# A change to a kernel

A Trainium2 kernel in raw Bass. Each change is traced through the code before it is run; then its result is given, and at the end why.

## The inputs

From the reference program:

~~~python
kernel_name = 'mk_lm_tower_d1_tok_ids256_r4_4ba8a2'
~~~

The reference program's inputs, by name, type and shape:

~~~text
x: int32 [4, 512]
fside_BS_continuous_positions: float32 [4, 512]
L0_tok_emb: float32 [64, 64]
L0_tok_locality_shapes: float32 [64, 4]
L0_tok_w1: float32 [128, 64, 7]
L0_tok_b1: float32 [128]
L0_tok_w2: float32 [64, 128, 5]
L0_tok_b2: float32 [64]
L0_tok_w3: float32 [1, 64, 3]
L0_tok_b3: float32 [1]
L0_tok_multiscale_widths: float32 [4]
L0_tok_scale_weights: float32 [4]
L0_attn_f_in_proj_w: float32 [256, 64]
L0_attn_f_in_proj_b: float32 [256]
L0_attn_f_x_proj_w: float32 [384, 128]
L0_attn_f_x_proj_b: float32 [384]
L0_attn_f_dt_bias: float32 [128]
L0_attn_f_A_log: float32 [128, 16]
L0_attn_f_D_skip: float32 [128]
L0_attn_f_out_proj_w: float32 [64, 128]
L0_attn_f_out_proj_b: float32 [64]
L0_attn_b_in_proj_w: float32 [256, 64]
L0_attn_b_in_proj_b: float32 [256]
L0_attn_b_x_proj_w: float32 [384, 128]
L0_attn_b_x_proj_b: float32 [384]
L0_attn_b_dt_bias: float32 [128]
L0_attn_b_A_log: float32 [128, 16]
L0_attn_b_D_skip: float32 [128]
L0_attn_b_out_proj_w: float32 [64, 128]
L0_attn_b_out_proj_b: float32 [64]
L0_attn_norm_w: float32 [64]
L0_attn_norm_b: float32 [64]
L0_attn_conv_w: float32 [64, 1, 3]
L0_attn_conv_b: float32 [64]
L0_ffn_attention_mask: float32 [8, 1, 1, 1024]
L0_ffn_wr: float32 [64, 1]
L0_ffn_br: float32 [1]
L0_ffn_w1: float32 [64, 256]
L0_ffn_b1: float32 [256]
L0_ffn_w2: float32 [256, 64]
L0_ffn_b2: float32 [64]
~~~

## The kernel

This version passes the check below. Parts that the changes do not touch are left out, as marked.

~~~python
from contextlib import ExitStack
import numpy as np
import concourse.bass as bass
from concourse import mybir
ALU = mybir.AluOpType
ACT = mybir.ActivationFunctionType
F32 = mybir.dt.float32
BF16 = mybir.dt.bfloat16
I32 = mybir.dt.int32
BATCH, SEQ, D = 4, 512, 64
VOCAB = 64
HID = 128
K1, K2, K3 = 7, 5, 3
KD = 3
SCALES = 4
ST = SEQ // 128
TILES = BATCH * ST
DI, HEADS, P_DIM, N_DIM = 128, 8, 16, 16
G = 4
PL = P_DIM // G
FF = 256
CAP = SEQ // 2 - 1
UNITS = 2 * BATCH
# ... lines 24 to 38 stand in the diff
    at, out = 0, {}
    for name, n in parts:
        out[name] = (at, at + n)
        at += n
    return out, at
W128, W128_N = columns(
    [("tok_w1", PAIRS * HID), ("embloc", D + 4), ("tok_w2", K2 * D), ("tok_b1", 1), ("b3", 1), ("widths", SCALES), ("sw", SCALES), ("br", 1),
     ("ffn_w2", 2 * D), ("ffn_b1", 2)]
    + [(f"{d}_{n}", k) for d in "fb" for n, k in
       (("xp_dt", DI), ("xp_B", DI), ("xp_C", DI), ("in_bx", 1), ("in_bz", 1), ("xp_bdt", 1), ("dt_bias", 1),
        ("xp_bB", 1), ("xp_bC", 1), ("D_skip", 1), ("A_log", P_DIM), ("out_w", D))])
W64, W64_N = columns(
# ... lines 51 to 56 stand in the diff
def make_plan():
    plan = {}
    def add(u, slot, name, v):
        plan.setdefault((u, slot), []).append((name, v))
    def steps(v, u, s, *which):
        for k, n in which:
            add(u, s + k, n, v)
    ln1 = ((0, "ln1_center"), (1, "ln1_square"), (2, "ln1_var"), (3, "ln1_rstd"), (4, "ln1_out"))
    front_in = ((0, "in_proj_x"), (1, "in_proj_z"))
# ... lines 66 to 72 left out
           (6, "ffn_rank_sum"), (7, "ffn_mask"), (8, "ffn_up"), (9, "ffn_gelu"), (10, "ffn_down"), (11, "ffn_out"))
    last_ffn = ((0, "ffn_route"), (1, "ffn_route_copy"), (2, "ffn_col"), (3, "ffn_col_copy"), (3, "ffn_up"),
                (3, "ffn_rank"), (4, "ffn_gelu"), (5, "ffn_rank_sum"), (6, "ffn_down"), (6, "ffn_mask"), (7, "ffn_out"))
# ... lines 76 to 83 stand in the diff
        if v >= 1:
            steps(v - 1, v, 5, *(post_f if v - 1 < BATCH else post_b))
        if v + 2 < BATCH:
# ... lines 87 to 93 left out
        if v - 2 >= BATCH:
            steps(v - 2, v, 4, *ffn)
        if v + 2 < UNITS:
            steps(v + 2, v, 14, *front_in)
# ... lines 98 to 107 stand in the diff
                "conv": ["cv"], "ffn_route": ["w"], "ffn_col": ["wc"], "ffn_rank_sum": ["rank"],
                "ffn_up": ["up0", "up1"], "ffn_down": ["y"]}
def number_fills():
    out, k = {}, 0
    for slot in SLOTS:
# ... lines 113 to 118 left out
def build(nc, ids, w64, w128, pos, const, out):
    with ExitStack() as ctx:
        def sb(name, shape, dt=F32):
            return ctx.enter_context(nc.sbuf_tensor(name, shape, dt))
        def sem(name):
            return ctx.enter_context(nc.semaphore(name))
        bank = [ctx.enter_context(nc.psum_tensor(f"bank{i}", [128, 512], F32)) for i in range(8)]
        gathered, ctx_logit, conv_ps, field_ps = bank[0:3], bank[3], bank[4:8], bank[0:2]
        dt_rep, dx_rep, y_ps, shared = bank[0:2], bank[2:4], bank[4:6], bank[6:8]
        ids_sb = sb("ids_sb", [128, BATCH, SEQ], I32)
        w64_sb = sb("w64_sb", [64, W64_N])
        w128_sb = sb("w128_sb", [128, W128_N])
        const_sb = sb("const_sb", [128, C128_N])
        pos_sb = sb("pos_sb", [128, BATCH, SEQ])
        def w64c(name, k=None):
            a, b = W64[name]
            return w64_sb[:, a:b] if k is None else w64_sb[:, a + k:a + k + 1]
        def w128c(name, k=None):
            a, b = W128[name]
            return w128_sb[:, a:b] if k is None else w128_sb[:, a + k:a + k + 1]
        def constc(name):
            a, b = C128[name]
            return const_sb[:, a:b]
        tok_w2 = w128c("tok_w2").rearrange("c (k o) -> c k o", k=K2)
        sel = constc("sel").rearrange("r (l n) -> r l n", l=PL)
        ssum = constc("ssum").rearrange("r (l n) -> r l n", l=PL)
# ... lines 145 to 155 stand in the diff
        inv_w = sb("inv_w", [128, TILES, SCALES])
        neg_half = sb("neg_half", [128, TILES, SCALES])
        amp_exp = sb("amp_exp", [128, TILES])
# ... lines 159 to 162 left out
        neg_b3 = sb("neg_b3", [128, 1])
        ctx_exp = sb("ctx_exp", [128, TILES])
# ... lines 165 to 167 left out
        amps = sb("amps", [128, TILES, SCALES, D])
        hid1 = sb("hid1", [HID, BATCH, SEQ + K2 - 1])
        hid2 = amps[0:D, :, :, :].rearrange("p j s e -> p (j s e)")[:, 0:BATCH * (SEQ + K3 - 1)].rearrange(
            "p (b t) -> p b t", b=BATCH)
        xd = sb("xd", [128, RX, SEQ])
        xd2 = sb("xd2", [128, 2, SEQ])
        nearest = sb("nearest", [128, SCALES, SEQ])
        turn = sb("turn", [128, RT, SCALES, SEQ])
        env = sb("env", [128, RE, SCALES, SEQ])
# ... lines 177 to 183 stand in the diff
        s_pad = sem("s_pad")
        s_gather = sem("s_gather")
        s_ampexp = sem("s_ampexp")
        s_param = sem("s_param")
# ... lines 188 to 192 left out
        s_conv3 = sem("s_conv3")
        s_negb3 = sem("s_negb3")
        s_ctxexp = sem("s_ctxexp")
        s_amps = sem("s_amps")
        s_xd = sem("s_xd")
        s_xd2 = sem("s_xd2")
        s_turn = sem("s_turn")
        s_env = sem("s_env")
        s_sin = sem("s_sin")
        s_wave = sem("s_wave")
        s_field = sem("s_field")
        s_fielddone = sem("s_fielddone")
        s_h1 = sem("s_h1")
# ... lines 206 to 215 left out
        S = {n: sem("s_" + n) for n in names}
        s_stack = [sem(f"s_stack{g}") for g in range(G)]
# ... lines 218 to 221 left out
        s_drive = sem("s_drive")
        s_state = sem("s_state")
        s_hc = sem("s_hc")
        s_ysum = sem("s_ysum")
        arena = [turn[:, i, :, :].rearrange("p s t -> p (s t)") for i in range(RT)]
# ... lines 227 to 261 stand in the diff
        out_bc = sb("out_bc", [D, 1])
        diag = sb("diag", [D, KD, D])
        neg_A = sb("neg_A", [128, 2, P_DIM])
        dt_b = sb("dt_b", [128, 2])
# ... lines 266 to 278 stand in the diff
                    if v >= 1:
                        sp_.wait_ge(s_dtrep, P_DIM * (v - 1) + PL * (g + 1))
                        sp_.wait_ge(s_dxrep, P_DIM * (v - 1) + PL * (g + 1))
# ... lines 282 to 284 left out
            for b in range(BATCH):
                sp_.wait_ge(S["out"], b + 1)
                sp_.dma_start(out[:, b, :], ffin[:, b % 2, :]).then_inc(s_outdma[b % 2], 16)
# ... lines 288 to 290 left out
        def _(pe):
            mm = nc.tensor.matmul
# ... lines 293 to 308 left out
            def conv2(b):
                pe.wait_ge(s_hid1, b + 1)
                for k in range(K2):
                    last = mm(conv_ps[b][0:D, :], tok_w2[:, k, :], hid1[:, b, k:k + SEQ], start=k == 0, stop=k == K2 - 1)
                last.then_inc(s_conv2, 1)
            def conv3(b):
                if b == 0:
                    pe.wait_ge(s_load[1], 16)
                    pe.wait_ge(s_load[3], 16)
                    mm(ctx_logit[0:D, TILES:TILES + 1], centering, w64c("f_out_b"), start=True, stop=True)
                pe.wait_ge(s_hid2, b + 1)
                for t in range(ST):
                    for k in range(K3):
                        last = mm(ctx_logit[:, b * ST + t:b * ST + t + 1],
                                  hid2[:, b, t * 128 + k:t * 128 + k + 128], w64c("w3", k),
                                  start=k == 0, stop=k == K3 - 1)
                last.then_inc(s_conv3, 1)
# ... lines 326 to 344 stand in the diff
                    pe.wait_ge(s_evac[k % 2], k // 2)
                for i, (lhsT, rhs) in enumerate(pairs):
                    last = mm(shared[k % 2][0:rows, 0:rhs.shape[-1]], lhsT, rhs, start=i == 0, stop=i == len(pairs) - 1)
                last.then_inc(s_fill[k % 2], 1)
            def small(name, v):
                d, b = divmod(v, BATCH)
                D_ = "fb"[d]
                if name == "ln1_center":
                    fill("m1", v, D, [(centering, h1[:, b, :])])
                elif name == "conv":
                    pe.wait_ge(S["diag"], 1)
# ... lines 356 to 362 stand in the diff
                        x = xn[:, b, 1:SEQ + 1]
                    else:
                        pe.wait_ge(S["y1n"], b + 1)
# ... lines 366 to 376 left out
                    fill("C", v, 128, [(w128c(D_ + "_xp_C"), xi[:, v % 3, :])])
                elif name == "out_proj":
                    pe.wait_ge(S["gate"], v + 1)
# ... lines 380 to 392 stand in the diff
                elif name == "ffn_col":
                    evacuated(pe, "w", v)
                    k = FILL["wc", v]
                    pe.wait_ge(s_evac[k % 2], k // 2)
                    for t in range(ST):
                        last = nc.tensor.transpose(shared[k % 2][:, t:t + 1], wrow[0:1, 0, t * 128:(t + 1) * 128], constc("one")[0:1, :])
                    last.then_inc(s_fill[k % 2], 1)
                elif name == "ffn_rank_sum":
# ... lines 401 to 403 left out
                    for t in range(ST):
                        mm(shared[k % 2][0:D, :], ones_bf[:, :], bits[t], start=t == 0, stop=False, skip_group_check=True)
                        last = mm(shared[k % 2][0:D, t * 128:(t + 1) * 128], ones_bf[:, :], tie[:, t, :], start=False,
# ... lines 407 to 416 left out
            def replicate(q, c):
                v, p = divmod(c, P_DIM)
                g, l = divmod(p, PL)
# ... lines 420 to 425 stand in the diff
            def sum_n(c):
                v, p = divmod(c, P_DIM)
                g, l = divmod(p, PL)
                if p == 0 and v >= 2:
                    pe.wait_ge(S["gate"], v - 1)
# ... lines 431 to 437 stand in the diff
                    c = u * P_DIM + s
                    if c == 0:
# ... lines 440 to 453 left out
        def _(ve):
            v_ = nc.vector
            chain = [0]
            def link(ins):
                chain[0] += 1
                ins.then_inc(s_dve, 1)
                ve.wait_ge(s_dve, chain[0])
# ... lines 461 to 465 left out
            v_.memset(hid2[:, :, 0:1], 0.0)
            v_.memset(hid2[:, :, SEQ + 1:SEQ + 2], 0.0)
# ... lines 468 to 474 stand in the diff
            v_.tensor_tensor(first_split[:, 2, :], first_rest[:, 0, :], first_split[:, 1, :], ALU.subtract).then_inc(s_first, 1)
            ve.wait_ge(s_load[0], 16)
            ve.wait_ge(s_load[3], 16)
            ve.wait_ge(s_pad, 1)
# ... lines 479 to 483 left out
            for k in range(3):
                n = min(6, TILES - 6 * k)
# ... lines 486 to 497 stand in the diff
            link(v_.tensor_scalar(width[:, :, :], width[:, :, :], 1e-5, None, ALU.add))
            link(v_.reciprocal(inv_w[:, :, :], width[:, :, :]))
            v_.scalar_tensor_tensor(neg_half[:, :, :], inv_w[:, :, :], -0.5, inv_w[:, :, :], ALU.mult, ALU.mult).then_inc(s_param, 1)
            v_.tensor_scalar(neg_b3[:, :], w128c("b3"), -1.0, None, ALU.mult).then_inc(s_negb3, 1)
            for d in range(2):
                last = v_.tensor_tensor(dt_b[:, d:d + 1], w128c("fb"[d] + "_xp_bdt"), w128c("fb"[d] + "_dt_bias"), ALU.add)
            last.then_inc(S["bias"], 1)
            link(v_.tensor_tensor(sw2[:, :], w128c("sw"), w128c("sw"), ALU.mult))
            ve.wait_ge(s_ampexp, 1)
# ... lines 507 to 513 stand in the diff
                link(v_.reciprocal(ctx_sig[:, :], ctx_den[:, :]))
                link(v_.tensor_tensor(ctx_w[:, :, :], over_scales(ctx_sig[:, :]), scale_w[:, :, :], ALU.mult))
                for b in range(BATCH):
# ... lines 517 to 553 stand in the diff
                return shared[k % 2], s_evac[k % 2]
            def small(name, v):
# ... lines 556 to 561 stand in the diff
                elif name == "dt_out":
                    ve.wait_ge(S["sp_parts"], v + 1)
                    if v:
                        ve.wait_ge(S["rest2"], 2 * v)
                        for g in range(G):
                            ve.wait_ge(s_stack[g], 16 * SPLITS * v)
                    link(v_.tensor_tensor(sp2[:, 0, :], sp[:, 2, :], sp2[:, 0, :], ALU.subtract))
                    v_.tensor_tensor(dt[:, 0, :], sp2[:, 0, :], sp[:, 1, :], ALU.add).then_inc(S["dt"], 1)
                elif name == "dtx_out":
                    ve.wait_ge(S["dt"], v + 1)
                    v_.tensor_tensor(dtx[:, 0, :], dt[:, 0, :], xi[:, v % 3, :], ALU.mult).then_inc(S["dtx"], 1)
                elif name == "gate":
                    if v:
                        filled(ve, "o", v - 1)
                    ve.wait_ge(s_ysum, P_DIM * (v + 1))
                    link(v_.scalar_tensor_tensor(gated[:, 0, :], xi[:, v % 3, :], w128c(D_ + "_D_skip"), y_ps[v % 2][:, :],
                                                 ALU.mult, ALU.add))
# ... lines 579 to 585 stand in the diff
                    ve.wait_ge(S["h1c"], b + 1)
                    v_.scalar_tensor_tensor(h1[:, b, :], ps[0:D, ::-1], w64c("b_out_b"), h1[:, b, :], ALU.add, ALU.add)\
# ... lines 588 to 594 stand in the diff
                elif name == "ffn_mask":
                    ps, ev = read("rank", v)
                    v_.scalar_tensor_tensor(mask[:, :], ps[0:D, :], CAP - 0.5, wrow[0:D, 0, :], ALU.is_lt, ALU.mult).then_inc(ev, 1)
                elif name == "ffn_rank":
                    evacuated(ve, "w", v)
                    evacuated(ve, "wc", v)
                    for t in range(ST):
# ... lines 602 to 605 left out
                        last = v_.scalar_tensor_tensor(tie[:, t, :], wrow[:, 0, here], wcol[:, t:t + 1], constc("tri"),
                                                       ALU.is_equal, ALU.mult)
                    last.then_inc(S["rankbits"], 1)
                elif name == "ffn_out":
                    ps, ev = read("y", v)
                    if b >= 2:
                        ve.wait_ge(s_outdma[b % 2], 16 * (b // 2))
                    evacuated(ve, "rank", v)
                    v_.scalar_tensor_tensor(ffin[:, b % 2, :], ps[0:D, :], w64c("ffn_b2"), mask[:, :], ALU.add, ALU.mult)\
                        .then_inc(ev, 1)
            def drive_step(c):
                v = c // P_DIM
# ... lines 618 to 632 stand in the diff
                    c = u * P_DIM + s
                    if c == 0:
# ... lines 635 to 639 left out
        def _(ac):
            act = nc.scalar.activation
            chain = [0]
            def link(ins):
# ... lines 644 to 708 stand in the diff
                return shared[k % 2], s_evac[k % 2]
            def rstd(product, v, out_):
                ps, ev = read(product, v)
                act(out_, ps[0:D, :], ACT.Ln, bias=constc("eps")[0:D, :]).then_inc(ev, 1)
                evacuated(ac, product, v)
            def small(name, v):
                d, b = divmod(v, BATCH)
                D_ = "fb"[d]
                if name == "ln1_square":
# ... lines 718 to 729 stand in the diff
                        ps, ev = read(product, v)
                        act(to[:, v % 3, :], ps[:, :], ACT.Silu, bias=w128c(D_ + bias)).then_inc(ev, 1)
                    nc.scalar.preload_act_table_set("natural_log_exp_and_others")
                elif name == "softplus_arg":
                    ps, ev = read("dt", v)
                    if v:
                        ac.wait_ge(S["dt"], v)
                    act(sp[:, 0, :], ps[:, :], ACT.Abs, bias=dt_b[:, d:d + 1]).then_inc(S["sp_arg"], 1)
                    act(sp[:, 1, :], ps[:, :], ACT.Relu, bias=dt_b[:, d:d + 1]).then_inc(ev, 1)
                elif name == "softplus_log":
# ... lines 740 to 743 left out
                    ps, ev = read("B", v)
# ... lines 745 to 747 left out
                elif name == "C_out":
                    ps, ev = read("C", v)
                    if v >= 2:
                        ac.wait_ge(s_hc, P_DIM * (v - 1))
                    act(Ct[:, v % 2, :], ps[:, :], ACT.Identity, bias=w128c(D_ + "_xp_bC")).then_inc(ev, 1)
                elif name == "conv_out":
                    ps, ev = read("cv", v)
                    act(hacc[:, b, :], ps[0:D, :], ACT.Copy).then_inc(ev, 1)
                elif name == "ln2_square":
# ... lines 757 to 781 stand in the diff
                        evacuated(ac, "rank", v - 1)
                    act(wrow[:, 0, :], ps[:, :], ACT.Identity, bias=w128c("br")).then_inc(ev, 1)
                elif name == "conv_gelu":
                    evacuated(ac, "cv", BATCH - 1)
                    act(hacc[:, :, :], hacc[:, :, :], ACT.Gelu, bias=w64c("conv_b")).then_inc(S["cgelu"], 1)
                    nc.scalar.preload_act_table_set("natural_log_exp_and_others")
                elif name == "ffn_gelu":
                    if b:
                        filled(ac, "y", v - 1)
                    for i in range(2):
                        ps, ev = read(f"up{i}", v)
                        act(ffh[:, i, :], ps[:, :], ACT.Gelu_apprx_tanh, bias=w128c("ffn_b1", i)).then_inc(ev, 1)
                    nc.scalar.preload_act_table_set("natural_log_exp_and_others")
            def decay_step(c):
                d, p = c // P_DIM // BATCH, c % P_DIM
                ac.wait_ge(s_dtrep, c + 1)
# ... lines 798 to 804 stand in the diff
                    c = u * P_DIM + s
                    if c == 0:
                        for k in range(LEAD_DECAY):
                            decay_step(k)
                    if c + LEAD_DECAY < UNITS * P_DIM:
                        decay_step(c + LEAD_DECAY)
# ... lines 811 to 825 stand in the diff
                    upper = cut(1)[:, q, :].bitcast(BF16).rearrange("p (t w) -> p t w", w=2)[:, :, 1]
                    tt(rest[:, q, :], cut(1)[:, q, :], upper, ALU.subtract).then_inc(S["rest"], 1)
                    po.wait_ge(S["rest"], 2 * v + q + 1)
                    upper = rest[:, q, :].bitcast(BF16).rearrange("p (t w) -> p t w", w=2)[:, :, 1]
                    tt(rest2[:, q, :], rest[:, q, :], upper, ALU.subtract).then_inc(S["rest2"], 1)
                elif name == "conv_add":
                    po.wait_ge(S["cgelu"], 1)
                    tt(h1[:, v, :], h1[:, v, :], hacc[:, v, :], ALU.add).then_inc(S["h1c"], 1)
                elif name == "residual":
                    po.wait_ge(S["xn3"], b + 1)
                    tt(h1[:, b, :], h1[:, b, :], xn[:, b, 1:SEQ + 1], ALU.add).then_inc(S["hx"], 1)
                elif name == "ffn_out":
                    evacuated(po, "y", v)
                    po.wait_ge(S["hx"], b + 1)
                    tt(ffin[:, b % 2, :], ffin[:, b % 2, :], h1[:, b, :], ALU.add).then_inc(S["out"], 1)
            def read_out(c):
                v = c // P_DIM
                if c % P_DIM == 0:
                    evacuated(po, "C", v)
                po.wait_ge(s_state, c + 1)
# ... lines 846 to 852 stand in the diff
                    read_out(u * P_DIM + s)
def constants():
# ... lines 855 to 864 left out
    c["place"] = np.tile(line.reshape(ST, 128).T, (1, BATCH))
# ... lines 866 to 928 left out
~~~

## The check

Each version is built for the chip and then run in the instruction-level simulator with its race detector on. The run must end, and the outputs must be finite and agree with the reference within bounds. A version can fail by a data race, a semaphore race, a deadlock, NaN or inf, wrong values, a read of memory that it has not written, or a refusal by the build. The simulator fills memory that was never written with NaN and refuses most reads of bytes that still belong to an earlier tile.

## Change 1, to the kernel above

~~~diff
--- before.py
+++ after.py
@@ -24,15 +24,16 @@
 LN_EPS = 1e-5
 ROUND = 1.5 * 2.0 ** 23
 TWO_PI = 6.283185
-RE = 8
-RT = 4
+RE = 6
+RT = 6
 RX = 3
+SLOTS_PER_TILE = 5
 SPLITS = 3
 PAIRS = (K1 + 1) // 2
-RC = 4
-RD = 6
-RS = 6
-RH = 7
+RC = 6
+RD = 8
+RS = 8
+RH = 8
 LEAD_DT, LEAD_DECAY = 3, 2
 LAG = 5
 def columns(parts):
@@ -51,6 +52,7 @@
     [("w3", K3), ("b2", 1), ("norm_w", 1), ("norm_b", 1),
      ("conv_w", KD), ("conv_b", 1), ("ffn_w1", FF), ("wr", 128), ("ffn_b2", 1)]
     + [(f"{d}_{n}", k) for d in "fb" for n, k in (("in_wx", DI), ("in_wz", DI), ("out_b", 1))])
+FIRST = PAIRS * HID + D + 4
 C128, C128_N = columns(
     [("sel", PL * 128), ("ssum", PL * 32), ("tri", 128), ("place", TILES), ("eps", 1), ("one", 1), ("mean", D), ("centering", D),
      ("eye", D), ("vocab", 1)])
@@ -76,8 +78,8 @@
     steps(0, -1, 0, *ln1)
     steps(0, -1, 5, *front_in)
     steps(0, -1, 7, *front)
-    steps(1, -1, 9, *ln1)
-    steps(1, -1, 14, *front_in)
+    steps(1, -1, 13, *ln1)
+    steps(1, -1, 18, *front_in)
     for v in range(UNITS):
         if v + 1 < UNITS:
             steps(v + 1, v, 0, *front)
@@ -98,10 +100,18 @@
     steps(UNITS - 2, UNITS, 0, *ffn)
     steps(UNITS - 1, UNITS, 0, *post_b)
     steps(UNITS - 1, UNITS, 9, *last_ffn)
-    slots = [(-1, s) for s in range(16)] + [(u, s) for u in range(UNITS) for s in range(P_DIM)]
+    slots = [(-1, s) for s in range(ST * SLOTS_PER_TILE)] + [(u, s) for u in range(UNITS) for s in range(P_DIM)]
     slots += [(UNITS, s) for s in range(32)]
     return plan, slots
 PLAN, SLOTS = make_plan()
+CORE_SLOTS = [slot for slot in SLOTS if slot[0] >= 0]
+def early_steps(j, ahead):
+    batch = range(TILES - ST, TILES)
+    groups = [k for k in batch if min(max(k + ahead, 0), TILES - 1) == j]
+    return [step for k in groups for s in range(SLOTS_PER_TILE)
+            for step in PLAN.get((-1, (k - batch[0]) * SLOTS_PER_TILE + s), [])]
+AHEAD_PE, AHEAD_ACT, AHEAD_POOL, AHEAD_DVE = -1, 1, 1, 2
+AMPS_AT = 6
 SHARED_FILLS = {"ln1_center": ["m1"], "ln1_var": ["v1"], "in_proj_x": ["xi"], "in_proj_z": ["z"], "x_proj_dt": ["dt"],
                 "x_proj_B": ["B"],
                 "x_proj_C": ["C"], "out_proj": ["o"], "ln2_var": ["v2"], "ln3_center": ["m3"], "ln3_var": ["v3"],
@@ -145,11 +155,12 @@
         mean64 = constc("mean")[0:D, :]
         centering = constc("centering")[0:D, :]
         hot = sb("hot", [128, BATCH, SEQ + K1 - 1], BF16)
-        first = w128_sb[:, 0:PAIRS * HID + D + 4]
-        first_rest = sb("first_rest", [128, 2, PAIRS * HID + D + 4])
-        first_split = sb("first_split", [128, SPLITS, PAIRS * HID + D + 4], BF16)
+        first = w128_sb[:, 0:FIRST]
+        first_rest = sb("first_rest", [128, 2, FIRST])
+        first_split = sb("first_split", [128, SPLITS, FIRST], BF16)
         loc = sb("loc", [128, TILES, D + 4])
         center = sb("center", [128, TILES])
+        neg_center = sb("neg_center", [128, TILES])
         absw = sb("absw", [128, TILES])
         phase = sb("phase", [128, TILES])
         width = sb("width", [128, TILES, SCALES])
@@ -177,7 +188,7 @@
         h1 = sb("h1", [D, BATCH, SEQ])
         xn = sb("xn", [D, BATCH, SEQ + 2])
         y1n = ids_sb[0:D, :, :].bitcast(F32)
-        s_load = [sem(f"s_load{i}") for i in range(5)]
+        s_load = [sem(f"s_load{i}") for i in range(6)]
         s_hot = sem("s_hot")
         s_first = sem("s_first")
         s_firsthi = sem("s_firsthi")
@@ -227,35 +238,31 @@
         arena += [env[:, i, :, :].rearrange("p s t -> p (s t)") for i in range(RE)]
         def cut(i, rows=128):
             return arena[i][0:rows, :].rearrange("p (a t) -> p a t", t=SEQ)
-        xi = cut(8)[:, 1:4]
-        zs = cut(0)[:, 0:3]
-        dt = cut(1)[:, 0:1]
-        dtx = cut(1)[:, 1:2]
-        rest = cut(1)[:, 2:4]
-        rest2 = nearest[:, 0:2, :]
+        xi, sp2 = cut(RT + RE - 2)[:, 0:3], cut(RT + RE - 2)[:, 3:4]
+        zs, gated = cut(RT + RE - 1)[:, 0:3], cut(RT + RE - 1)[:, 3:4]
+        dt, dtx, rest = (cut(RT - 2)[:, i:i + n] for i, n in ((0, 1), (1, 1), (2, 2)))
+        sp = cut(RT - 1)[:, 0:3]
+        hot_f = hot[:, :, :].rearrange("p b t -> p (b t)").bitcast(F32)
+        ln1_x, ln1_sq, ln1_r = hot_f[0:D, 0:SEQ], hot_f[0:D, SEQ:2 * SEQ], cut(RT - 1, D)[:, 3, :]
+        Bt, Ct = hid1[:, 0:2, 0:SEQ], hid1[:, 2:4, 0:SEQ]
+        rest2 = first_rest[:, :, 0:SEQ]
         stack = amps[:, :, :, :].rearrange("p j s e -> p (j s e)").rearrange("p (q g t) -> p q g t", q=2, g=G)
         stack_hi = amps[:, :, :, :].rearrange("p j s e -> p (j s e)").bitcast(BF16).rearrange(
             "p (q g t w) -> p q g t w", q=2, g=G, w=2)[:, :, :, :, 1]
-        Bt = cut(2)[:, 0:2]
-        Ct = cut(2)[:, 2:4]
-        decay = [cut(3)[:, i, :] for i in range(4)] + [nearest[:, i, :] for i in (2, 3)]
-        drive = cut(4)
-        state = [cut(5)[:, i, :] for i in range(4)] + [xd2[:, i, :] for i in range(2)]
-        hc = [cut(6)[:, i, :] for i in range(4)] + [xd[:, i, :] for i in range(RX)]
-        gated = cut(7)[:, 0:1]
-        sp = cut(7)[:, 1:4]
-        sp2 = cut(8)[:, 0:1]
-        ln_a = cut(9, D)
-        ln_b = cut(10, D)
-        hacc = cut(11, D)
+        pool_ = [cut(i)[:, k, :] for i in (*range(RT - 2), *range(RT, RT + RE - 2)) for k in range(4)]
+        hacc = cut(RT + RE - 3, D)
+        pool_ = pool_[:-4]
+        ln_a, ln_b = (cut(RT + RE - 4, D)[:, 2 * i:2 * i + 2] for i in range(2))
+        pool_ = pool_[:-4] + [nearest[:, i, :] for i in range(4)] + [xd[:, i, :] for i in range(RX)] + [xd2[:, i, :] for i in range(2)]
+        decay, drive, state, hc = ([pool_.pop(0) for _ in range(n)] for n in (RD, RC, RS, RH))
         wrow = pos_sb[:, 0:1, :]
         bits = [hot[:, t, 0:SEQ] for t in range(ST)]
         tie = sb("tie", [128, ST, 128], BF16)
         ones_bf = sb("ones_bf", [128, D], BF16)
         wcol = sb("wcol", [128, ST])
         ffh = pos_sb[:, 1:3, :]
-        ffin = hid1[0:D, :, 0:SEQ]
-        mask = hid1[0:D, 2, 0:SEQ]
+        ffin = hacc[:, 0:2, :]
+        mask = hacc[:, 2, :]
         sel_bf = sb("sel_bf", [128, PL, 128], BF16)
         out_wc = sb("out_wc", [128, D])
         out_wsum = sb("out_wsum", [128, 1])
@@ -266,13 +273,14 @@
         block = ctx.enter_context(nc.Block())
         @block.sync
         def _(sp_):
-            sp_.dma_start(w128_sb[:, :], w128).then_inc(s_load[2], 16)
+            sp_.dma_start(first, w128[:, 0:FIRST]).then_inc(s_load[5], 16)
             sp_.dma_start(const_sb[:, :], const).then_inc(s_load[3], 16)
             sp_.dma_start(ids_sb[:, :, :], ids).then_inc(s_load[0], 16)
+            sp_.dma_start(w128_sb[:, FIRST:], w128[:, FIRST:]).then_inc(s_load[2], 16)
             sp_.dma_start(w64_sb[:, :], w64).then_inc(s_load[1], 16)
             sp_.dma_start(pos_sb[:, :, :], pos).then_inc(s_load[4], 16)
             sources = (cut(1)[:, 0:2], cut(1)[:, 2:4], rest2)
-            sp_.wait_ge(S["sel"], 2)
+            sp_.wait_ge(s_field, TILES)
             for v in range(UNITS):
                 sp_.wait_ge(S["rest2"], 2 * v + 2)
                 for g in range(G):
@@ -326,19 +334,6 @@
             for conv in (conv1, conv2, conv3):
                 for b in range(BATCH):
                     conv(b)
-            for j in range(TILES):
-                b, t = divmod(j, ST)
-                if t == 0:
-                    pe.wait_ge(s_amps, b + 1)
-                    if b >= 2:
-                        pe.wait_ge(s_h1, b - 1)
-                pe.wait_ge(s_wave, j + 1)
-                for s in range(SCALES):
-                    last = mm(field_ps[b % 2][0:D, :], amps[:, j, s, :], env[:, j % RE, s, :],
-                              start=t == 0 and s == 0, stop=t == ST - 1 and s == SCALES - 1)
-                last.then_inc(s_field, 1)
-            pe.wait_ge(s_h1, BATCH)
-            pe.wait_ge(S["sel"], 2)
             def fill(product, v, rows, pairs):
                 k = FILL[product, v]
                 if k >= 2:
@@ -356,7 +351,7 @@
                     fill("cv", v, D, [(diag[:, k, :], xn[:, b, k:k + SEQ]) for k in range(KD)])
                 elif name == "ln1_var":
                     evacuated(pe, "m1", v)
-                    fill("v1", v, D, [(mean64, ln_b[:, 0, :])])
+                    fill("v1", v, D, [(mean64, ln1_sq)])
                 elif name in ("in_proj_x", "in_proj_z"):
                     if d == 0:
                         pe.wait_ge(S["xn"], b + 1)
@@ -380,13 +375,13 @@
                     fill("o", v, D, [(w128c("b_out_w") if d else out_wc[:, :], gated[:, 0, :])])
                 elif name == "ln2_var":
                     evacuated(pe, "o", v)
-                    fill("v2", v, D, [(mean64, ln_b[:, 1, :])])
+                    fill("v2", v, D, [(mean64, ln_b[:, 0, :])])
                 elif name == "ln3_center":
                     evacuated(pe, "o", v)
                     fill("m3", v, D, [(centering, h1[:, b, :])])
                 elif name == "ln3_var":
                     evacuated(pe, "m3", v)
-                    fill("v3", v, D, [(mean64, ln_b[:, 1, :])])
+                    fill("v3", v, D, [(mean64, ln_b[:, 0, :])])
                 elif name == "ffn_route":
                     pe.wait_ge(S["xn3"], b + 1)
                     fill("w", v, 128, [(w64c("wr"), xn[:, b, 1:SEQ + 1])])
@@ -420,6 +415,8 @@
                 rep, made, used = ((dt_rep, s_dtrep, s_decay), (dx_rep, s_dxrep, s_drive))[q]
                 if l == 0:
                     pe.wait_ge(s_stack[g], 16 * SPLITS * (v + 1))
+                    if v == 0:
+                        pe.wait_ge(S["sel"], g + 2)
                 if c >= 2:
                     pe.wait_ge(used, c - 1)
                 mm(rep[c % 2][:, :], sel_bf[:, l, :], stack_hi[:, q, g, :], start=True, stop=True).then_inc(made, 1)
@@ -431,7 +428,21 @@
                 pe.wait_ge(s_hc, c + 1)
                 mm(y_ps[v % 2][32 * g:32 * g + 32, :], ssum[:, l, :], hc[c % RH], start=l == 0, stop=l == PL - 1,
                    tile_position=(0, 32 * g)).then_inc(s_ysum, 1)
-            for u, s in SLOTS:
+            for j in range(TILES):
+                b, t = divmod(j, ST)
+                if t == 0:
+                    pe.wait_ge(s_amps, b + 1)
+                    if b >= 2:
+                        pe.wait_ge(s_h1, b - 1)
+                pe.wait_ge(s_wave, j + 1)
+                for s in range(SCALES):
+                    last = mm(field_ps[b % 2][0:D, :], amps[:, j, s, :], env[:, j % RE, s, :],
+                              start=t == 0 and s == 0, stop=t == ST - 1 and s == SCALES - 1)
+                last.then_inc(s_field, 1)
+                for name, v in early_steps(j, AHEAD_PE):
+                    small(name, v)
+            pe.wait_ge(s_h1, BATCH)
+            for u, s in CORE_SLOTS:
                 for name, v in PLAN.get((u, s), []):
                     small(name, v)
                 if 0 <= u < UNITS:
@@ -468,7 +479,7 @@
             v_.memset(xn[:, :, 0:1], 0.0)
             v_.memset(ones_bf[:, :], 1.0)
             v_.memset(xn[:, :, SEQ + 1:SEQ + 2], 0.0).then_inc(s_pad, 1)
-            ve.wait_ge(s_load[2], 16)
+            ve.wait_ge(s_load[5], 16)
             ve.wait_ge(s_firsthi, 1)
             link(v_.tensor_tensor(first_rest[:, 0, :], first, first_split[:, 0, :], ALU.subtract))
             link(v_.tensor_copy(first_split[:, 1, :], first_rest[:, 0, :]))
@@ -486,12 +497,14 @@
                 ve.wait_ge(s_gather, 6 * k + n)
                 last = v_.tensor_copy(loc[:, 6 * k:6 * k + n, :], gathered[k][:, 0:n * (D + 4)].rearrange("p (j e) -> p j e", j=n))
             link(last)
+            ve.wait_ge(s_load[2], 16)
             def over_scales(a):
                 return a.unsqueeze(2).to_broadcast([128, TILES, SCALES])
             def over_tiles(a):
                 return a.unsqueeze(1).to_broadcast([128, TILES, SCALES])
             lshift, lwidth, lamp, lphase = (loc[:, :, D + k] for k in range(4))
-            v_.scalar_tensor_tensor(center[:, :], lshift, 0.05, constc("place"), ALU.mult, ALU.add)
+            link(v_.scalar_tensor_tensor(center[:, :], lshift, 0.05, constc("place"), ALU.mult, ALU.add))
+            v_.tensor_scalar(neg_center[:, :], center[:, :], -1.0, None, ALU.mult)
             v_.tensor_scalar(phase[:, :], lphase, 0.5, 0.25, ALU.mult, ALU.add)
             link(v_.scalar_tensor_tensor(absw[:, :], lwidth, -1.0, lwidth, ALU.mult, ALU.max))
             link(v_.tensor_tensor(width[:, :, :], over_scales(absw[:, :]), over_tiles(w128c("widths")), ALU.mult))
@@ -507,7 +520,15 @@
             link(v_.tensor_scalar(amp_den[:, :], amp_exp[:, :], 1.0, None, ALU.add))
             link(v_.reciprocal(amp_scale[:, :], amp_den[:, :]))
             link(v_.tensor_tensor(scale_w[:, :, :], over_scales(amp_scale[:, :]), over_tiles(sw2[:, :]), ALU.mult))
-            ve.wait_ge(s_load[4], 16)
+            v_.memset(sel_bf[SPLITS * 32:128, :, :], 0.0)
+            v_.tensor_copy(sel_bf[0:SPLITS * 32, :, :], sel[0:SPLITS * 32, :, :]).then_inc(S["sel"], 1)
+            ve.wait_ge(s_load[1], 16)
+            link(v_.tensor_reduce(out_wsum[:, :], w128c("f_out_w"), mybir.AxisListType.X, ALU.add))
+            link(v_.tensor_scalar(out_wsum[:, :], out_wsum[:, :], -1.0 / D, None, ALU.mult))
+            v_.tensor_scalar(out_wc[:, :], w128c("f_out_w"), out_wsum[:, :], None, ALU.add).then_inc(S["outwc"], 1)
+            for k in range(KD):
+                last = v_.tensor_scalar(diag[:, k, :], constc("eye")[0:D, :], w64c("conv_w", k), None, ALU.mult)
+            last.then_inc(S["diag"], 1)
             def amplitudes():
                 ve.wait_ge(s_ctxexp, 1)
                 link(v_.tensor_scalar(ctx_den[:, :], ctx_exp[:, :], 1.0, None, ALU.add))
@@ -517,37 +538,6 @@
                     js = slice(b * ST, (b + 1) * ST)
                     v_.tensor_tensor(amps[:, js, :, :], loc[:, js, 0:D].unsqueeze(2).to_broadcast([128, ST, SCALES, D]),
                                      ctx_w[:, js, :].unsqueeze(3).to_broadcast([128, ST, SCALES, D]), ALU.mult).then_inc(s_amps, 1)
-            for j in range(TILES):
-                b = j // ST
-                if j >= RX:
-                    ve.wait_ge(s_xd2, j - RX + 1)
-                if j >= RT:
-                    ve.wait_ge(s_wave, j - RT + 1)
-                v_.tensor_scalar(xd[:, j % RX, :], pos_sb[:, b, :], center[:, j:j + 1], None, ALU.subtract).then_inc(s_xd, 1)
-                ve.wait_ge(s_xd, j + 1)
-                for s in range(SCALES):
-                    last = v_.tensor_scalar(turn[:, j % RT, s, :], xd[:, j % RX, :], inv_w[:, j, s:s + 1], phase[:, j:j + 1],
-                                            ALU.mult, ALU.add)
-                link(last)
-                link(v_.tensor_scalar(nearest[:, :, :], turn[:, j % RT, :, :], ROUND, -ROUND, ALU.add, ALU.add))
-                v_.tensor_tensor(turn[:, j % RT, :, :], turn[:, j % RT, :, :], nearest[:, :, :], ALU.subtract).then_inc(s_turn, 1)
-                ve.wait_ge(s_turn, j + 1)
-                if j == RT:
-                    amplitudes()
-            ve.wait_ge(s_field, TILES)
-            ve.wait_ge(s_sin, TILES)
-            for tile in decay:
-                last = v_.memset(tile[:, 0:1], 0.0)
-            last.then_inc(S["A"], 1)
-            v_.memset(stack[SPLITS * 32:128, :, :, :], 0.0).then_inc(S["sel"], 1)
-            v_.memset(sel_bf[SPLITS * 32:128, :, :], 0.0)
-            v_.tensor_copy(sel_bf[0:SPLITS * 32, :, :], sel[0:SPLITS * 32, :, :]).then_inc(S["sel"], 1)
-            link(v_.tensor_reduce(out_wsum[:, :], w128c("f_out_w"), mybir.AxisListType.X, ALU.add))
-            link(v_.tensor_scalar(out_wsum[:, :], out_wsum[:, :], -1.0 / D, None, ALU.mult))
-            v_.tensor_scalar(out_wc[:, :], w128c("f_out_w"), out_wsum[:, :], None, ALU.add).then_inc(S["outwc"], 1)
-            for k in range(KD):
-                last = v_.tensor_scalar(diag[:, k, :], constc("eye")[0:D, :], w64c("conv_w", k), None, ALU.mult)
-            last.then_inc(S["diag"], 1)
             def read(product, v):
                 k = FILL[product, v]
                 filled(ve, product, v)
@@ -556,6 +546,9 @@
                 d, b = divmod(v, BATCH)
                 D_ = "fb"[d]
                 if name == "dt_log1p":
+                    if v == 0:
+                        ve.wait_ge(s_field, ST * (BATCH - 1))
+                        ve.wait_ge(s_wave, ST * (BATCH - 1))
                     ve.wait_ge(S["sp_abs"], v + 1)
                     link(v_.tensor_scalar(sp2[:, 0, :], sp[:, 0, :], 1.0, -1.0, ALU.add, ALU.add))
                     link(v_.tensor_tensor(sp2[:, 0, :], sp2[:, 0, :], sp[:, 0, :], ALU.subtract))
@@ -579,7 +572,7 @@
                     v_.tensor_tensor(gated[:, 0, :], gated[:, 0, :], zs[:, v % 3, :], ALU.mult).then_inc(S["gate"], 1)
                 elif name == "ln2_scale":
                     ve.wait_ge(S["rstd2"], b + 1)
-                    v_.scalar_tensor_tensor(ln_b[:, 1, :], ln_a[:, 1, :], w64c("norm_w"), ln_b[:, 3, :], ALU.mult, ALU.mult)\
+                    v_.scalar_tensor_tensor(ln_b[:, 0, :], ln_a[:, 0, :], w64c("norm_w"), ln_b[:, 1, :], ALU.mult, ALU.mult)\
                         .then_inc(S["sc2"], 1)
                 elif name == "h2":
                     ps, ev = read("o", v)
@@ -588,7 +581,7 @@
                         .then_inc(ev, 1)
                 elif name == "ln3_out":
                     ve.wait_ge(S["rstd3"], b + 1)
-                    v_.tensor_tensor(xn[:, b, 1:SEQ + 1], ln_a[:, 2, :], ln_b[:, 3, :], ALU.mult).then_inc(S["xn3"], 1)
+                    v_.tensor_tensor(xn[:, b, 1:SEQ + 1], ln_a[:, 1, :], ln_b[:, 1, :], ALU.mult).then_inc(S["xn3"], 1)
                 elif name == "ffn_col_copy":
                     ps, ev = read("wc", v)
                     v_.tensor_copy(wcol[:, :], ps[:, 0:ST]).then_inc(ev, 1)
@@ -618,15 +611,39 @@
                 if c % P_DIM == 0:
                     evacuated(ve, "B", v)
                 ve.wait_ge(s_dxrep, c + 1)
-                v_.tensor_tensor(drive[:, c % RC, :], dx_rep[c % 2][:, :], Bt[:, v % 2, :], ALU.mult).then_inc(s_drive, 1)
+                v_.tensor_tensor(drive[c % RC], dx_rep[c % 2][:, :], Bt[:, v % 2, :], ALU.mult).then_inc(s_drive, 1)
             def scan_step(c):
                 ve.wait_ge(s_decay, c + 1)
                 ve.wait_ge(s_drive, c + 1)
                 if c >= RS:
                     ve.wait_ge(s_hc, c - RS + 1)
-                v_.tensor_tensor_scan(state[c % RS], decay[c % RD], drive[:, c % RC, :], 0.0,
+                v_.tensor_tensor_scan(state[c % RS], decay[c % RD], drive[c % RC], 0.0,
                                       ALU.mult, ALU.add).then_inc(s_state, 1)
-            for u, s in SLOTS:
+            ve.wait_ge(s_load[4], 16)
+            for j in range(TILES):
+                b = j // ST
+                if j >= RX:
+                    ve.wait_ge(s_turn, j - RX + 1)
+                if j >= RT:
+                    ve.wait_ge(s_wave, j - RT + 1)
+                v_.tensor_scalar(xd[:, j % RX, :], pos_sb[:, b, :], center[:, j:j + 1], None, ALU.subtract).then_inc(s_xd, 1)
+                ve.wait_ge(s_xd, j + 1)
+                for s in range(SCALES):
+                    last = v_.tensor_scalar(turn[:, j % RT, s, :], xd[:, j % RX, :], inv_w[:, j, s:s + 1], phase[:, j:j + 1],
+                                            ALU.mult, ALU.add)
+                link(last)
+                link(v_.tensor_scalar(nearest[:, :, :], turn[:, j % RT, :, :], ROUND, -ROUND, ALU.add, ALU.add))
+                v_.tensor_tensor(turn[:, j % RT, :, :], turn[:, j % RT, :, :], nearest[:, :, :], ALU.subtract).then_inc(s_turn, 1)
+                ve.wait_ge(s_turn, j + 1)
+                if j == AMPS_AT:
+                    amplitudes()
+                for name, v in early_steps(j, AHEAD_DVE):
+                    small(name, v)
+            ve.wait_ge(s_field, TILES)
+            for tile in decay:
+                last = v_.memset(tile[:, 0:1], 0.0)
+            last.then_inc(S["A"], 1)
+            for u, s in CORE_SLOTS:
                 for name, v in PLAN.get((u, s), []):
                     small(name, v)
                 if 0 <= u < UNITS:
@@ -644,65 +661,38 @@
                 chain[0] += 1
                 ins.then_inc(s_act, 1)
                 ac.wait_ge(s_act, chain[0])
+            ac.wait_ge(s_load[5], 16)
+            act(first_split[:, 0, :], first, ACT.Copy).then_inc(s_firsthi, 1)
+            ac.wait_ge(s_param, 1)
+            act(amp_exp[:, :], loc[:, :, D + 2], ACT.Exp, scale=-1.0).then_inc(s_ampexp, 1)
             ac.wait_ge(s_load[2], 16)
-            act(first_split[:, 0, :], first, ACT.Copy).then_inc(s_firsthi, 1)
-            ac.wait_ge(s_load[3], 16)
             for d in range(2):
                 last = act(neg_A[:, d, :], w128c("fb"[d] + "_A_log"), ACT.Exp)
             link(last)
             link(act(neg_A[:, :, :], neg_A[:, :, :], ACT.Copy, scale=-1.0))
-            ac.wait_ge(s_param, 1)
-            act(amp_exp[:, :], loc[:, :, D + 2], ACT.Exp, scale=-1.0).then_inc(s_ampexp, 1)
-            ac.wait_ge(s_negb3, 1)
+            ac.wait_ge(s_load[4], 16)
             def hidden1(b):
                 ac.wait_ge(s_conv1, b + 1)
                 act(hid1[:, b, 2:2 + SEQ], conv_ps[b][:, :], ACT.Gelu, bias=w128c("tok_b1")).then_inc(s_hid1, 1)
             def hidden2(b):
                 ac.wait_ge(s_conv2, b + 1)
                 act(hid2[:, b, 1:1 + SEQ], conv_ps[b][0:D, :], ACT.Gelu, bias=w64c("b2")).then_inc(s_hid2, 1)
-            def envelopes(b):
-                for j in range(b * ST, (b + 1) * ST):
-                    ac.wait_ge(s_xd, j + 1)
-                    if j >= 2:
-                        ac.wait_ge(s_env, j - 1)
-                    act(xd2[:, j % 2, :], xd[:, j % RX, :], ACT.Square).then_inc(s_xd2, 1)
-                    ac.wait_ge(s_xd2, j + 1)
-                    if j >= RE:
-                        ac.wait_ge(s_field, j - RE + 1)
-                    for s in range(SCALES):
-                        last = act(env[:, j % RE, s, :], xd2[:, j % 2, :], ACT.Exp, scale=neg_half[:, j, s:s + 1])
-                    last.then_inc(s_env, 1)
-            def waves(b):
-                for j in range(b * ST, (b + 1) * ST):
-                    ac.wait_ge(s_turn, j + 1)
-                    act(turn[:, j % RT, :, :], turn[:, j % RT, :, :], ACT.Sin, scale=TWO_PI).then_inc(s_sin, 1)
+            def envelope(j):
+                if j >= 2:
+                    ac.wait_ge(s_env, j - 1)
+                act(xd2[:, j % 2, :], pos_sb[:, j // ST, :], ACT.Square, bias=neg_center[:, j:j + 1]).then_inc(s_xd2, 1)
+                ac.wait_ge(s_xd2, j + 1)
+                if j >= RE:
+                    ac.wait_ge(s_field, j - RE + 1)
+                for s in range(SCALES):
+                    last = act(env[:, j % RE, s, :], xd2[:, j % 2, :], ACT.Exp, scale=neg_half[:, j, s:s + 1])
+                last.then_inc(s_env, 1)
+            def wave(j):
+                ac.wait_ge(s_turn, j + 1)
+                act(turn[:, j % RT, :, :], turn[:, j % RT, :, :], ACT.Sin, scale=TWO_PI).then_inc(s_sin, 1)
             def field_out(b):
                 ac.wait_ge(s_field, ST * (b + 1))
                 act(h1[:, b, :], field_ps[b % 2][0:D, :], ACT.Copy).then_inc(s_h1, 1)
-            envelopes(0)
-            for b in range(BATCH):
-                hidden1(b)
-            waves(0)
-            ac.wait_ge(s_load[1], 16)
-            for b in range(BATCH):
-                hidden2(b)
-            ac.wait_ge(s_conv3, BATCH)
-            act(ctx_exp[:, :], ctx_logit[:, 0:TILES], ACT.Exp, bias=neg_b3[:, :], scale=-1.0).then_inc(s_ctxexp, 1)
-            envelopes(1)
-            waves(1)
-            envelopes(2)
-            field_out(0)
-            waves(2)
-            envelopes(3)
-            field_out(1)
-            waves(3)
-            nc.scalar.preload_act_table_set("natural_log_exp_and_others")
-            field_out(2)
-            field_out(3)
-            act(out_bc[:, :], ctx_logit[0:D, TILES:TILES + 1], ACT.Copy).then_inc(S["outbc"], 1)
-            ac.wait_ge(S["outbc"], 1)
-            ac.wait_ge(S["A"], 1)
-            ac.wait_ge(S["bias"], 1)
             def read(product, v):
                 k = FILL[product, v]
                 filled(ac, product, v)
@@ -718,12 +708,16 @@
                     ps, ev = read("m1", v)
                     if b:
                         ac.wait_ge(S["xn"], b)
-                    act(ln_a[:, 0, :], ps[0:D, :], ACT.Copy)
-                    act(ln_b[:, 0, :], ps[0:D, :], ACT.Square).then_inc(ev, 1)
+                    act(ln1_x, ps[0:D, :], ACT.Copy)
+                    act(ln1_sq, ps[0:D, :], ACT.Square).then_inc(ev, 1)
                 elif name == "ln1_rstd":
-                    rstd("v1", v, ln_b[:, 2, :])
-                    act(ln_b[:, 2, :], ln_b[:, 2, :], ACT.Exp, scale=-0.5).then_inc(S["rstd1"], 1)
+                    if v == 0:
+                        ac.wait_ge(s_wave, ST * (BATCH - 1))
+                    rstd("v1", v, ln1_r)
+                    act(ln1_r, ln1_r, ACT.Exp, scale=-0.5).then_inc(S["rstd1"], 1)
                 elif name == "silu":
+                    if v == 0:
+                        ac.wait_ge(s_field, ST * (BATCH - 1))
                     if v >= 3:
                         ac.wait_ge(S["gate"], v - 2)
                     for product, bias, to in (("xi", "_in_bx", xi), ("z", "_in_bz", zs)):
@@ -757,25 +751,25 @@
                     ps, ev = read("o", v)
                     if b:
                         ac.wait_ge(S["sc2"], b)
-                    act(ln_a[:, 1, :], ps[0:D, :], ACT.Identity, bias=out_bc[:, :])
-                    act(ln_b[:, 1, :], ps[0:D, :], ACT.Square, bias=out_bc[:, :]).then_inc(ev, 1)
+                    act(ln_a[:, 0, :], ps[0:D, :], ACT.Identity, bias=out_bc[:, :])
+                    act(ln_b[:, 0, :], ps[0:D, :], ACT.Square, bias=out_bc[:, :]).then_inc(ev, 1)
                 elif name == "ln2_rstd":
-                    rstd("v2", v, ln_b[:, 3, :])
-                    act(ln_b[:, 3, :], ln_b[:, 3, :], ACT.Exp, scale=-0.5).then_inc(S["rstd2"], 1)
+                    rstd("v2", v, ln_b[:, 1, :])
+                    act(ln_b[:, 1, :], ln_b[:, 1, :], ACT.Exp, scale=-0.5).then_inc(S["rstd2"], 1)
                 elif name == "ln2_out":
                     ac.wait_ge(S["sc2"], b + 1)
-                    act(y1n[:, b, ::-1], ln_b[:, 1, :], ACT.Identity, bias=w64c("norm_b")).then_inc(S["y1n"], 1)
+                    act(y1n[:, b, ::-1], ln_b[:, 0, :], ACT.Identity, bias=w64c("norm_b")).then_inc(S["y1n"], 1)
                 elif name == "ln3_square":
                     ps, ev = read("m3", v)
                     if b:
                         ac.wait_ge(S["xn3"], b)
-                    act(ln_a[:, 2, :], ps[0:D, :], ACT.Copy)
-                    act(ln_b[:, 1, :], ps[0:D, :], ACT.Square).then_inc(ev, 1)
+                    act(ln_a[:, 1, :], ps[0:D, :], ACT.Copy)
+                    act(ln_b[:, 0, :], ps[0:D, :], ACT.Square).then_inc(ev, 1)
                 elif name == "ln3_rstd":
                     if b:
                         ac.wait_ge(S["xn3"], b)
-                    rstd("v3", v, ln_b[:, 3, :])
-                    act(ln_b[:, 3, :], ln_b[:, 3, :], ACT.Exp, scale=-0.5).then_inc(S["rstd3"], 1)
+                    rstd("v3", v, ln_b[:, 1, :])
+                    act(ln_b[:, 1, :], ln_b[:, 1, :], ACT.Exp, scale=-0.5).then_inc(S["rstd3"], 1)
                 elif name == "ffn_route_copy":
                     ps, ev = read("w", v)
                     if b:
@@ -798,7 +792,40 @@
                 if c >= RD:
                     ac.wait_ge(s_state, c - RD + 1)
                 act(decay[c % RD][:, 1:], dt_rep[c % 2][:, 1:], ACT.Exp, scale=neg_A[:, d, p:p + 1]).then_inc(s_decay, 1)
-            for u, s in SLOTS:
+            def tiles(step, b):
+                for j in range(b * ST, (b + 1) * ST):
+                    step(j)
+            for b in range(BATCH):
+                hidden1(b)
+            tiles(envelope, 0)
+            tiles(wave, 0)
+            ac.wait_ge(s_load[1], 16)
+            for b in range(BATCH):
+                hidden2(b)
+            for j in range(ST, RE):
+                envelope(j)
+            ac.wait_ge(s_conv3, BATCH)
+            ac.wait_ge(s_negb3, 1)
+            act(ctx_exp[:, :], ctx_logit[:, 0:TILES], ACT.Exp, bias=neg_b3[:, :], scale=-1.0).then_inc(s_ctxexp, 1)
+            act(out_bc[:, :], ctx_logit[0:D, TILES:TILES + 1], ACT.Copy).then_inc(S["outbc"], 1)
+            for j in range(RE, 2 * ST):
+                envelope(j)
+            tiles(wave, 1)
+            for b in range(2, BATCH):
+                tiles(envelope, b)
+                field_out(b - 2)
+                if b < BATCH - 1:
+                    tiles(wave, b)
+            for j in range(TILES - ST, TILES):
+                wave(j)
+                if j == TILES - ST:
+                    field_out(BATCH - 2)
+                for name, v in early_steps(j, AHEAD_ACT):
+                    small(name, v)
+            field_out(BATCH - 1)
+            ac.wait_ge(S["A"], 1)
+            ac.wait_ge(S["bias"], 1)
+            for u, s in CORE_SLOTS:
                 for name, v in PLAN.get((u, s), []):
                     small(name, v)
                 if 0 <= u < UNITS:
@@ -811,15 +838,11 @@
         @block.gpsimd
         def _(po):
             tt = nc.gpsimd.tensor_tensor
-            for j in range(TILES):
-                po.wait_ge(s_env, j + 1)
-                po.wait_ge(s_sin, j + 1)
-                tt(env[:, j % RE, :, :], env[:, j % RE, :, :], turn[:, j % RT, :, :], ALU.mult).then_inc(s_wave, 1)
             def small(name, v):
                 d, b = divmod(v, BATCH)
                 if name == "ln1_out":
                     po.wait_ge(S["rstd1"], b + 1)
-                    tt(xn[:, b, 1:SEQ + 1], ln_a[:, 0, :], ln_b[:, 2, :], ALU.mult).then_inc(S["xn"], 1)
+                    tt(xn[:, b, 1:SEQ + 1], ln1_x, ln1_r, ALU.mult).then_inc(S["xn"], 1)
                 elif name in ("dt_parts", "dtx_parts"):
                     q = int(name == "dtx_parts")
                     po.wait_ge(S["dtx" if q else "dt"], v + 1)
@@ -846,7 +869,16 @@
                 if c >= RH:
                     po.wait_ge(s_ysum, c - RH + 1)
                 tt(hc[c % RH], state[c % RS], Ct[:, v % 2, :], ALU.mult).then_inc(s_hc, 1)
-            for u, s in SLOTS:
+            for j in range(TILES):
+                po.wait_ge(s_env, j + 1)
+                po.wait_ge(s_sin, j + 1)
+                tt(env[:, j % RE, :, :], env[:, j % RE, :, :], turn[:, j % RT, :, :], ALU.mult).then_inc(s_wave, 1)
+                for name, v in early_steps(j, AHEAD_POOL):
+                    small(name, v)
+            po.wait_ge(s_field, TILES)
+            for g in range(G):
+                nc.gpsimd.memset(stack[SPLITS * 32:128, :, g, :], 0.0).then_inc(S["sel"], 1)
+            for u, s in CORE_SLOTS:
                 for name, v in PLAN.get((u, s), []):
                     small(name, v)
                 if 0 <= u < UNITS:
~~~

### Trace

1. Hunks in order.
- Constants: RE 8 to 6, RT 4 to 6, RC/RD/RS/RH 6/8/8/8. New `FIRST`; `steps(1, -1, ...)` moves to 13 and 18. `CORE_SLOTS`, `early_steps` and the AHEAD constants are new.
- Buffers: `neg_center` added, `s_load` has 6 entries. The arena is recarved: `xi`, `zs`, `dt`, `dtx`, `rest`, `sp`, `ln1_*`, `Bt`, `Ct`, `rest2`, `decay`/`drive`/`state`/`hc` all change place.
- SP: `w128` load is split in two; the wait becomes `s_field >= TILES`.
- PE: the field loop moves down and runs early steps; `S["sel"]` is waited per g.
- DVE: setup work is hoisted, the turn loop is moved, the decay memset comes after `s_field`.
- ACT: the envelope squares `pos_sb` with a bias; waves are interleaved with early steps.
- Pool: runs early steps, then zeroes `stack` rows 96 to 127.

2. Loads. `first` is columns 0:580 (4*128 + 64 + 4). DVE and ACT wait `s_load[5]` for it and `s_load[2]` before the other `w128` columns. ACT's `hidden1` bias follows its `s_load[2]` wait. `neg_center` is written by DVE before `neg_half`, which increments `s_param` later on the same queue; ACT waits `s_param`. It also waits `s_load[4]` before `pos_sb`. Those close.

3. Startup order: can the early steps deadlock? Batch groups are k = 12..15. PE runs group 12 at j=11, ACT and Pool at j=13, DVE at j=14. PE at j=11 (`ln1_var`) needs ACT's `ln1_square` after `wave(13)`. That needs `s_turn >= 14`; DVE at j=13 needs `s_wave >= 8`, which Pool can reach. ACT's envelopes 12..15 need `s_field` at most 10, and `field_out(2)` needs 12, incremented by PE before its j=11 early steps. PE at j=12 needs `s_h1 >= 2`, from `field_out(1)`, earlier on ACT. `in_proj_x` at j=12 needs `xn` from Pool at j=13, which needs env and sin 14. All reachable; no cycle shows in the printed lines.

4. New aliases. `hot` has 4*518 = 2072 bf16, or 1036 fp32, so `ln1_x` and `ln1_sq` (1024) fit. `rest2` takes 512 of the 580 columns of `first_rest`. `xi` is cut(10) = env slot 4 (last j=10) and `zs` cut(11) (last j=11); `silu` at v=0 waits `s_field >= 12`, enough. `dt` is cut(4), turn slot 4 (last j=10), guarded by `s_wave >= 12` in `dt_log1p`; `sp` is cut(5), last j=11, whose ACT user `ln1_rstd` waits `s_wave >= 12` earlier. These are covered.

5. `S["sel"]` counts 1 from DVE plus 4 from Pool. Could g=0's wait for 2 be met by Pool alone? Pool starts after `s_field >= 16`, which needs `s_amps`, issued by DVE after the `sel_bf` copy and several linked instructions. DVE's 1 therefore comes first, and g+2 means Pool's memset g is done.

6. Moved names against their readers. Now `dt, dtx, rest = (cut(RT - 2)...)` with RT=6 means cut(4): `dt` is cut(4)[:,0], `dtx` cut(4)[:,1], `rest` cut(4)[:,2:4]. Three unchanged lines still name the old place:
`sources = (cut(1)[:, 0:2], cut(1)[:, 2:4], rest2)` on SP, and on Pool
`upper = cut(1)[:, q, :].bitcast(BF16)...` with `tt(rest[:, q, :], cut(1)[:, q, :], upper, ALU.subtract)`.
Does anything put dt into cut(1)? `dt_out` writes `dt[:, 0, :]`, `dtx_out` writes `dtx[:, 0, :]`; both are cut(4). Nothing does.

7. Who owns cut(1) now? `pool_` begins with cut(0)[:,0..3], cut(1)[:,0..3], and so on through cut(3). `decay` pops the first RD=8, so decay[4..7] are cut(1)[:,0..3]. During the fields, cut(1) is turn slot 1 (j=1, 7, 13). So `dt_parts` reads a sine tile at v=0, and decay[4] or decay[5] later.

8. Are those reads ordered against the decay writers?
- DVE runs `for tile in decay: v_.memset(tile[:, 0:1], 0.0)` after `s_field >= 16` only. Pool's v=0 `dt_parts` and `dtx_parts` come after its j=15 wave or in the core slots, past the `s_wave` increment that leads to `s_field`. That wait does not order column 0 of decay[4] and decay[5] with their reads; whether another one does depends on the exact slot, which lies in omitted plan lines.
- SP's DMAs read cut(1) for groups 0..3. PE's `replicate` for c=4 waits only `s_stack[1]`, and ACT's `decay_step(4)` then waits `s_dtrep >= 5` and writes decay[4][:,1:] over all 128 partitions. Nothing there waits for the g=2 and g=3 DMAs, which carry separate semaphores. The Trainium skill's DMA page states that DMAs complete in no guaranteed order per issuing engine, so g=1 finishing does not cover g=2 or g=3.

9. Middle trip, v=1. `front` for unit 1 is planned inside u=0, so Pool's `dt_parts` for v=1 reads cut(1)[:,0] = decay[4] while ACT rewrites decay[4] at c=4, 12, 20 and so on. `decay_step` waits `s_dtrep`, about PE's `replicate`, and `s_state`, about the scan; none covers Pool's `S["rest"]` or SP's `s_stack` reads for the next unit. Pool waits `S["dt"] >= 2`, about DVE's cut(4). The read and the ACT write have no edge in either direction. This holds on any placement of the omitted slots, because the last decay write of decay[4] in u=0 is c=12 and the first of u=1 is c=20, with no reader-side wait.

10. Values: the split would also carry sines or decays in place of dt and dtx, so the numbers would be wrong even without a race. The sines read at v=0 are finite, so neither NaN nor an unwritten read comes earlier: turn slot 1 was fully written.

11. Weighing: the startup shows no cycle and no illegal operand. The stale cut(1) gives wrong values at the end, but the race detector meets the unordered accesses first, between Pool or SP reads of cut(1) and DVE or ACT writes of decay[4..7]. The forecast is a data race, with wrong values as the fallback.

Verdict before the run: it fails with a data race (chance of passing: 3 in 100).

### Result

The version failed with a data race.

~~~text
RaceCondition: Single-core race (core 0)
READ(turn) without proper synchronization with prior op WRITE(turn) which is DVE instruction #175, but this READ is only synchronized with DVE instructions through #170. The current op is SDMA packets on HWDGE queue of SP (qSPDynamicHW) engines 0,1,2,3,4,5,6,7,8,9,10,11,12,13,14,15 (#6 on engine 0).
Prior Instruction I-1969 : DVE Memset out=[dt.float32@turn_set+2048:[[12288, 128], [1, 1]]] mode=Const constant=0 
Current Instruction I-60 :  SP DMACopy wait:S[s_rest2]>=2 out=[dt.float32@amps_set:[[4096, 32], [2048, 2], [1, 512]]] in=[dt.float32@turn_set+2048:[[12288, 32], [512, 2], [1, 512]]] queue=qSPDynamicHW mode=Copy oob_is_err=True cce_op=AluOpType.bypass single_packet=False ant_dge_precooked=False  update:S[s_stack0]+=16
~~~

## Trying a fix

Steps 6 to 8 found it. SDMA I-60 reads `turn_set+2048`, planes 0 and 1 of `cut(1)`, against DVE memset I-1969, the decay column clear. `sources` and both Pool reads must follow `dt`, `dtx` and `rest` into `cut(RT - 2)`; a wait alone would leave wrong values.

~~~diff
--- before.py
+++ after.py
@@ -280,5 +280,5 @@
             sp_.dma_start(w64_sb[:, :], w64).then_inc(s_load[1], 16)
             sp_.dma_start(pos_sb[:, :, :], pos).then_inc(s_load[4], 16)
-            sources = (cut(1)[:, 0:2], cut(1)[:, 2:4], rest2)
+            sources = (cut(RT - 2)[:, 0:2], rest, rest2)
             sp_.wait_ge(s_field, TILES)
             for v in range(UNITS):
@@ -847,6 +847,6 @@
                     q = int(name == "dtx_parts")
                     po.wait_ge(S["dtx" if q else "dt"], v + 1)
-                    upper = cut(1)[:, q, :].bitcast(BF16).rearrange("p (t w) -> p t w", w=2)[:, :, 1]
-                    tt(rest[:, q, :], cut(1)[:, q, :], upper, ALU.subtract).then_inc(S["rest"], 1)
+                    upper = cut(RT - 2)[:, q, :].bitcast(BF16).rearrange("p (t w) -> p t w", w=2)[:, :, 1]
+                    tt(rest[:, q, :], cut(RT - 2)[:, q, :], upper, ALU.subtract).then_inc(S["rest"], 1)
                     po.wait_ge(S["rest"], 2 * v + q + 1)
                     upper = rest[:, q, :].bitcast(BF16).rearrange("p (t w) -> p t w", w=2)[:, :, 1]
~~~

The readers then use slot 4, which `pool_` leaves out. Reuse is guarded: `dt_out` waits for `S["rest2"]` and all four `s_stack` counts, and Pool waits for `S["dt"]` or `S["dtx"]`. No memory or semaphore count changes. The remaining risk is a second fault the first one hid, such as `ffin` and `mask` now sharing `hacc` with `conv_add`, whose order rests on plan lines left out. The printed waits otherwise close, so a pass is likely. Chance of passing: 83 in 100.

The patched version failed with a data race.

~~~text
RaceCondition: Serialization hazard (Pool instruction with Q7 core 0 writing SBUF partitions 96-111 then Pool instruction with Q7 core 6 writing SBUF partitions 96-111): the earlier instruction is Pool instruction #31 and engine Pool is only synchronized with Pool instructions through #28 when the current instruction issues; two Q7 cores both reading, or both writing, the same 16 SBUF partitions at the same time can corrupt data and hang the Pool engine (seen on trn2 hardware). Make the Pool engine wait for the earlier instruction's completion before it issues the current one.
Earlier instruction:
I-3943 :  PL Memset out=[dt.float32@amps_set+394752:[[4096, 32], [2048, 2], [1, 512]]] mode=Const constant=0  update:S[s_sel]++1
Current instruction:
[cut]
~~~

### A second try, on top of the first

The first fault is gone; another, which it hid, now shows. The earlier instruction is the Pool memset of `stack` at `amps_set+394752`: 96*4096 + 3*512, so g=3. It starts at partition 96, so Q7 core 0 writes partitions 96 to 111. The current instruction is cut; its core 6 writes the same rows, which fits a 128-partition `tt` from partition 0, likely a split or `read_out`. Pool is synchronized through #28 only, and the memset is #31. The loop over `range(G)`, which the change moved to Pool, increments `S["sel"]`, but only PE waits for it. Pool must wait for DVE's 1 plus G increments. One wait after the loop covers every later Pool instruction, whatever the left-out plan issues first.

~~~diff
--- before.py
+++ after.py
@@ -879,4 +879,5 @@
             for g in range(G):
                 nc.gpsimd.memset(stack[SPLITS * 32:128, :, g, :], 0.0).then_inc(S["sel"], 1)
+            po.wait_ge(S["sel"], G + 1)
             for u, s in CORE_SLOTS:
                 for name, v in PLAN.get((u, s), []):
~~~

The count 5 is reached only when DVE's `sel_bf` copy and all four memsets are done, so later Pool work is ordered behind them. DVE's increment precedes the fields and needs nothing from Pool after the loop, so no cycle arises. The memsets share cores among themselves, and the other printed Pool operands start at partition 0. What remains is a hidden fault further on, above all the reuse of `hacc` for `ffin` and `mask`, which is a modest risk. Chance of passing: 82 in 100.

The patched version passed the check.

The run confirms both cures together; the wait was not run without the first try, and nothing was run on a chip. "The printed waits otherwise close" in the first forecast is false: no printed wait held Pool's next compute instruction behind all four memsets. The feared `hacc` fault did not show. Naming "a split or `read_out`" was a guess at left-out slots. The wait gives up the overlap of the memsets with later Pool work.

## Why change 1 failed

The rule, that a read must be ordered after a write of the same bytes, is the message's. Before the change `dt`, `dtx` and `rest` were themselves in `cut(1)`, no `decay` tile was, and `dt_out` waited for `S["rest2"]` and `s_stack` before reuse.

The second rule is also a message's: two Q7 cores must not both read, or both write, the same 16 partitions at the same time. A Pool operand's cores are counted from its start partition, so issue order alone does not keep them apart. Before the change DVE wrote these `stack` rows, so no Pool memset was there.

A chip would be harmed: by the code, SP and Pool take sine or decay values in place of dt and dtx whatever the timing. Not run. The second hazard is real on trn2 as well.

The trace in hindsight. The forecast was right. Steps 6 and 7 decided it. The reported pair is SP's read against DVE's column memset; step 8 treated that memset only against Pool, and tested SP's DMAs only against ACT's decay writes.

Step 5 treats Pool's memsets only as a count for PE. The trace did not check them against the Pool work that follows, where the second fault was.

Step 8 is false where it says DVE's memset comes "after `s_field >= 16` only": the DVE loop's early steps and their waits also precede it. It is also false that PE's `replicate` for c=4 "waits only `s_stack[1]`": it also waits for `S["sel"]` and, from c=2 on, for `used`, and it has waited for `s_stack[0]` before. None of these covers the DMAs of groups 2 and 3.

Step 9 is false in "none covers Pool's `S["rest"]` or SP's `s_stack` reads for the next unit" for SP's groups 0 and 1 and for Pool: before the c=20 write, PE's `replicate` has waited `s_stack[0]` and `s_stack[1]` ahead of `s_dtrep`, and those SP copies waited `S["rest2"]`, which Pool increments after its reads of `cut(1)`. Groups 2 and 3 are not covered. For the same reason step 9 is false in "no edge in either direction" and in "This holds on any placement of the omitted slots": Pool's v=1 read is ordered before the c=20 write, and its order against the c=12 write depends on the left-out slots.

Step 9's placing of `dt_parts` in `front` and step 8's Pool placement rested on left-out plan lines; `steps(v + 1, v, 0, *front)` itself is printed. Step 10's wrong values were not run.

To carry over. When a change moves named views to another arena slot, search for every use that still spells out the old slot index, and check who owns that slot now and what orders the two. When it puts an instruction on Pool whose operand starts at another partition than those of the Pool instructions around it, check which Q7 cores share its 16-partition groups with every Pool instruction that no wait orders against it.
